# A change to a kernel

A Trainium2 kernel in raw Bass. Each change is traced through the code before it is run; then its result is given, and at the end why.

## The inputs

From the reference program:

~~~python
kernel_name = 'mk_perceiver_d2_seqx_r2_3ed189'
~~~

The reference program's inputs, by name, type and shape:

~~~text
x: float32 [8, 64, 512]
ctx_768: float32 [8, 1601, 384]
mask_BxS2_bk0: bool [8, 1601]
mask_BxS_bf1: bool [8, 64]
mask_BxS2_bf1: bool [8, 1601]
L0_xattn_ln_x_g: float32 [384]
L0_xattn_ln_x_b: float32 [384]
L0_xattn_ln_l_g: float32 [512]
L0_xattn_ln_l_b: float32 [512]
L0_xattn_qn_g: float32 [64]
L0_xattn_kn_g: float32 [64]
L0_xattn_Wq: float32 [512, 512]
L0_xattn_Wkv: float32 [1024, 384]
L0_xattn_Wlkv: float32 [1024, 512]
L0_xattn_Wo: float32 [512, 512]
L0_xattn_bo: float32 [512]
L0_attn_qkv_w: float32 [512, 1536]
L0_attn_qkv_b: float32 [1536]
L0_attn_out_w: float32 [512, 512]
L0_attn_out_b: float32 [512]
L0_ffn_Wg_s: float32 [1024, 512]
L0_ffn_Wu_s: float32 [1024, 512]
L0_ffn_Wd_s: float32 [512, 1024]
L0_ffn_Wg: float32 [8, 1024, 512]
L0_ffn_Wu: float32 [8, 1024, 512]
L0_ffn_Wd: float32 [8, 512, 1024]
L0_ffn_Wr: float32 [8, 512]
L0_ffn_rb: float32 [8]
L1_xattn_Wq: float32 [512, 128]
L1_xattn_Wk: float32 [384, 128]
L1_xattn_Wv: float32 [384, 512]
L1_xattn_W_film_in: float32 [512, 1024]
L1_xattn_b_film_in: float32 [1024]
L1_xattn_W_film_out: float32 [512, 1024]
L1_xattn_b_film_out: float32 [1024]
L1_xattn_g_norm_in: float32 [512]
L1_xattn_b_norm_in: float32 [512]
L1_xattn_g_norm_out: float32 [512]
L1_xattn_b_norm_out: float32 [512]
L1_xattn_g_ffn: float32 [512]
L1_xattn_b_ffn: float32 [512]
L1_xattn_W1: float32 [512, 2048]
L1_xattn_b1: float32 [2048]
L1_xattn_W2: float32 [2048, 512]
L1_xattn_b2: float32 [512]
L1_xattn_log_dt: float32 [512]
L1_xattn_A_re: float32 [512, 64]
L1_xattn_A_im: float32 [512, 64]
L1_xattn_C_re: float32 [512, 64]
L1_xattn_C_im: float32 [512, 64]
L1_xattn_D_skip: float32 [512]
L1_xattn_mod_gate: float32 []
L1_attn_wq: float32 [512, 512]
L1_attn_wk: float32 [512, 32]
L1_attn_wv: float32 [512, 32]
L1_attn_wo: float32 [512, 512]
L1_ffn_Wr: float32 [512, 8]
L1_ffn_W1: float32 [8, 512, 2048]
L1_ffn_W2: float32 [8, 2048, 512]
~~~

## The kernel

This version passes the check below. Parts that the changes do not touch are left out, as marked.

~~~python
from contextlib import ExitStack
import numpy as np
import concourse.bass as bass
from concourse import mybir
ALU = mybir.AluOpType
ACT = mybir.ActivationFunctionType
AXX = mybir.AxisListType.X
F32 = mybir.dt.float32
F32R = mybir.dt.float32r
BF16 = mybir.dt.bfloat16
U8 = mybir.dt.uint8
P = 128
NB, SEQ, D = 8, 64, 512
TOK = NB * SEQ
NT = TOK // P
KD = D // P
CTX, DC = 1601, 384
# ... lines 18 to 20 left out
CT = CFULL + 1
KEYS = CTX + SEQ
EPS = 1e-5
MASKED = -1e30
FIRST = 1
class Steps:
    def __init__(self, eng, sem, base=0):
        self.eng, self.sem, self.n, self.base = eng, sem, 0, base
    def did(self, ins):
        ins.then_inc(self.sem, 1)
        self.n += 1
    def wait(self):
        self.eng.wait_ge(self.sem, self.base + self.n)
# ... lines 34 to 37 left out
class Core:
    def __init__(self, nc, ctx, dram, out, debug):
        self.nc, self.dram, self.out, self.debug = nc, dram, out, debug
        self.ident = ctx.enter_context(nc.sbuf_tensor("ident", [P, P], F32))
        self.eps = ctx.enter_context(nc.sbuf_tensor("eps", [P, 1], F32))
        self.zero = ctx.enter_context(nc.sbuf_tensor("zero", [P, 1, 1], F32))
        self.kern = ctx.enter_context(nc.sbuf_tensor("kern", [P, KD, SEQ], F32))
# ... lines 45 to 49 left out
class Stage:
# ... lines 51 to 60 left out
    def sb(self, name, shape, dt=F32):
        return self.ctx.enter_context(self.nc.sbuf_tensor(f"{self.name}_{name}", shape, dt))
    def ps(self, name, shape, dt=F32):
        return self.ctx.enter_context(self.nc.psum_tensor(f"{self.name}_{name}", shape, dt))
    def sem(self, name):
        self.sems.append(self.nc.alloc_semaphore(f"{self.name}_{name}"))
        return self.sems[-1]
# ... lines 68 to 76 left out
class Norm:
# ... lines 78 to 84 left out
        self.own, self.inverted = s.sem(f"{name}_own"), s.sem(f"{name}_inverted")
    def on_vector(self, dve, src, dst, turn=0):
# ... lines 87 to 93 left out
        dve.reciprocal(self.rstd[:], self.rstd[:]).then_inc(self.inverted, 1)
# ... lines 95 to 108 left out
def transpose_tokens(pe, turned_psum, src, ident, ready, filled, drained=None, n=NT):
    pe.wait_ge(*ready)
    for t in range(n):
        if drained is not None and t >= 2:
            pe.wait_ge(drained, t - 1)
        for k in range(KD):
            last = pe.transpose(turned_psum[t % 2][:, k, :], src[:, t, k * P:(k + 1) * P], ident)
        last.then_inc(filled, 1)
def xattn0_queries(g, q_T, kl_T):
    nc, d = g.nc, g.dram
    with Stage(nc, "a1") as s:
# ... lines 120 to 131 left out
        turned = [s.ps(f"turned{i}", [P, KD, P]) for i in range(2)]
        proj = [s.ps(f"proj{i}", [P, D]) for i in range(2)]
        back = [s.ps(f"back{i}", [P, KD, P]) for i in range(2)]
# ... lines 135 to 150 left out
        def _(dve):
# ... lines 152 to 164 left out
            for n in range(2 * NT):
# ... lines 166 to 168 left out
                dve.tensor_reduce(ss[:, n % 2, :], sq[:, n % 2, :].rearrange("p (h c) -> p h c", h=8),
                                  AXX, ALU.add).then_inc(summed, 1)
# ... lines 171 to 174 left out
                if n < NT:
                    own.did(ins)
                    own.wait()
                    ins = dve.tensor_tensor(h, h, qk[:].unsqueeze(1).to_broadcast([P, 8, 64]), ALU.mult)
                ins.then_inc(heads_made, 1)
        def put_back(act, n):
# ... lines 181 to 183 left out
            act.activation(dst[:, :, t * P:(t + 1) * P], back[n % 2][:], ACT.Copy).then_inc(back_out, 1)
# ... lines 185 to 199 left out
        def _(pe):
            transpose_tokens(pe, turned, g.hn, g.ident[:], (norm.normed, 2 * NT), turned_full, turned_out)
            pe.wait_ge(turned_out, NT)
            for n in range(2 * NT + 1):
# ... lines 204 to 211 left out
                if n >= 1:
# ... lines 213 to 216 left out
                    for k in range(KD):
                        last = pe.transpose(back[m % 2][:, k, :], heads[:, m % 2, k * P:(k + 1) * P], g.ident[:])
                    last.then_inc(back_full, 1)
def xattn0_context(g, q_T, kl_T, latent_probs):
    nc, d = g.nc, g.dram
    PAIRS = 4
    PER_RING = CT * 2 + PAIRS * 4
# ... lines 224 to 228 left out
    with Stage(nc, "a2") as s:
# ... lines 230 to 250 left out
        total = s.sb("total", [P, 2])
        inv = s.sb("inv", [P, 2])
        probs_T = s.sb("probs_T", [P, CT, D])
        mixed = s.sb("mixed", [P, KC, D])
        wk = mixed
        ring = [s.ps(f"ring{i}", [P, 4, P]) for i in range(3)]
        ks = [s.ps(f"ks{i}", [P, D]) for i in range(2)]
        mix = [s.ps(f"mix{i}", [P, D]) for i in range(KC)]
# ... lines 259 to 264 left out
        ring_full, ring_out = s.sem("ring_full"), s.sem("ring_out")
# ... lines 266 to 271 left out
        row_top, exped, probs_ready = s.sem("row_top"), s.sem("exped"), s.sem("probs_ready")
# ... lines 273 to 318 left out
        def _(pool):
# ... lines 320 to 327 left out
            with pool.Fori(0, NB // 2) as i:
                for par in range(2):
                    b = i * 2 + par
                    for n, (lo, hi) in enumerate(GROUPS):
# ... lines 332 to 338 left out
                        pool.tensor_tensor(part, part, gain[0:m].unsqueeze(1).to_broadcast([m, hi - lo, DC]),
                                           ALU.mult).then_inc(pool_own, 1)
                        pool.wait_ge(pool_own, b * PER + (n + 3))
                        pool.tensor_tensor(part, part, bias[0:m].unsqueeze(1).to_broadcast([m, hi - lo, DC]),
# ... lines 343 to 346 left out
                    pool.tensor_scalar(mask[:, 0:CTX], mask8[:, par, :], -MASKED, MASKED, ALU.mult,
# ... lines 348 to 355 left out
        def _(dve):
# ... lines 357 to 378 left out
            def normalise_group(own, b, par, n):
# ... lines 380 to 382 left out
                own.did(dve.reciprocal(rstd[0:m, lo:hi], rstd[0:m, lo:hi]))
# ... lines 384 to 388 left out
            def sum_squares(b, par, t):
                m, i = size(t), (par * CT + t) % 2
                dve.wait_ge(squared, b * CT + (t + 1))
                dve.tensor_reduce(ss[0:m, i, :], keys[0:m, i, :].rearrange("p (h c) -> p h c", h=8),
                                  AXX, ALU.add).then_inc(summed, 1)
# ... lines 394 to 401 left out
            def take_scores(own, b, par, pair, c):
# ... lines 403 to 406 left out
                dve.tensor_tensor_reduce(out=probs[:, pair % 2, lo:hi], in0=ks[(par * PER_KS + n) % 2][:, 0:hi - lo],
                                         in1=mask[:, lo:hi], scale=1.0, scalar=-3e38, op0=ALU.add, op1=ALU.max,
                                         accum_out=top4[:, pair % 2, c:c + 1]).then_inc(ks_out, 1)
            def scale_probs(own, b, pair):
                dve.wait_ge(exped, b * PAIRS + (pair + 1))
                own.did(dve.reciprocal(inv[:, pair % 2:pair % 2 + 1], total[:, pair % 2:pair % 2 + 1]))
# ... lines 413 to 415 left out
            with dve.Fori(0, NB // 2) as i:
                for par in range(2):
# ... lines 418 to 433 left out
                    for pair in range(PAIRS):
# ... lines 435 to 439 left out
                        dve.tensor_reduce(neg_top[:, pair % 2:pair % 2 + 1], top4[:, pair % 2, :], AXX, ALU.max,
# ... lines 441 to 444 left out
        def _(act):
# ... lines 446 to 449 left out
            act.activation(wk_high[:], wk[:], ACT.Copy).then_inc(wk_high_ready, 1)
            def put_context(b, par, t):
# ... lines 452 to 457 left out
                act.activation(xn_T[:, (par * CT + t) % 2, :, 0:m], ring[(par * PER_RING + n) % 3][:, 0:KC, 0:m],
                               ACT.Copy).then_inc(ring_out, 1)
                if t % 2 == 0:
                    act.wait_ge(ring_out, b * PER_RING + (n + 1 + 3))
                    act.activation(xn_high[:, (par * CT + t) % 2, :, 0:m], xn_T[:, (par * CT + t) % 2, :, 0:m],
                                   ACT.Copy).then_inc(high_ready, 1)
# ... lines 464 to 480 left out
            def put_keys(b, par, t):
                m, n = size(t), turn(t, 1)
                act.wait_ge(ring_full, b * PER_RING + (n + 1) + FIRST)
                act.activation(k_T[:, :, t * P:t * P + m], ring[(par * PER_RING + n) % 3][:, :, 0:m],
                               ACT.Copy).then_inc(ring_out, 1)
            def exponentials(b, pair):
                act.wait_ge(row_top, b * PAIRS + (pair + 1))
                act.activation(probs[:, pair % 2, :], probs[:, pair % 2, :], ACT.Exp,
                               bias=neg_top[:, pair % 2:pair % 2 + 1],
                               accum_out=total[:, pair % 2:pair % 2 + 1]).then_inc(exped, 1)
            def put_probs(b, par, pair):
                for q in range(4):
                    n = 2 * CT + pair * 4 + q
                    bank = ring[(par * PER_RING + n) % 3]
                    act.wait_ge(ring_full, b * PER_RING + (n + 1) + FIRST)
                    cols = slice(pair * P, (pair + 1) * P)
                    if q < 3:
                        act.activation(probs_T[:, 4 * q:4 * q + 4, cols], bank[:], ACT.Copy).then_inc(ring_out, 1)
                    else:
                        act.activation(probs_T[0:CLAST, CFULL, cols], bank[0:CLAST, 0, :], ACT.Copy)
                        act.activation(latent_probs[:, bass.ds(b, 1), cols], bank[0:SEQ, 1, :].unsqueeze(1),
                                       ACT.Copy).then_inc(ring_out, 1)
            def put_mixed(b):
                act.wait_ge(mix_stored, b * (16 * KC) + FIRST)
                for f in range(KC):
                    act.wait_ge(mix_full, b * KC + (f + 1))
                    act.activation(mixed[:, f, :], mix[f][:], ACT.Copy).then_inc(mix_out, 1)
# ... lines 508 to 531 left out
        def _(pe):
# ... lines 533 to 535 left out
            def turn_context(b, par, t):
# ... lines 537 to 540 left out
                for k in range(KC):
                    last = pe.transpose(ring[(par * PER_RING + n) % 3][:, k, 0:m], xn[0:m, par, t, k * P:(k + 1) * P],
                                        g.ident[0:m, 0:m])
# ... lines 544 to 552 left out
            def turn_keys(b, par, t):
# ... lines 554 to 556 left out
                for k in range(4):
                    last = pe.transpose(ring[(par * PER_RING + n) % 3][:, k, 0:m],
                                        keys[0:m, (par * CT + t) % 2, k * P:(k + 1) * P], g.ident[0:m, 0:m])
                last.then_inc(ring_full, 1)
            def scores(b, par, pair):
# ... lines 562 to 566 left out
            def turn_probs(b, par, pair):
                pe.wait_ge(probs_ready, b * PAIRS + (pair + 1))
                for q in range(4):
                    n = 2 * CT + pair * 4 + q
                    bank = ring[(par * PER_RING + n) % 3]
                    pe.wait_ge(ring_out, b * PER_RING + (n + 1))
                    if q < 3:
                        for j in range(4):
                            t = 4 * q + j
                            last = pe.transpose(bank[:, j, :], probs[:, pair % 2, t * P:(t + 1) * P], g.ident[:])
                    else:
                        pe.transpose(bank[0:CLAST, 0, :], probs[:, pair % 2, CFULL * P:CTX], g.ident[:])
                        last = pe.transpose(bank[0:SEQ, 1, :], probs[:, pair % 2, CTX:KEYS], g.ident[:])
                    last.then_inc(ring_full, 1)
            with pe.Fori(0, NB // 2) as i:
                for par in range(2):
# ... lines 583 to 592 left out
                    scores(b, par, 0)
                    for pair in range(PAIRS):
                        if pair + 1 < PAIRS:
                            scores(b, par, pair + 1)
                        turn_probs(b, par, pair)
                    pe.wait_ge(ring_out, b * PER_RING + (PER_RING + 3))
                    for f in range(KC):
                        pe.wait_ge(mix_out, b * KC + FIRST)
                        for t in range(CT):
                            m = size(t)
                            last = pe.matmul(mix[f][:], xn[0:m, par, t, f * P:(f + 1) * P], probs_T[0:m, t, :],
                                             start=(t == 0), stop=(t == CT - 1))
                        last.then_inc(mix_full, 1)
def xattn0_output(g, latent_probs):
    nc, d = g.nc, g.dram
    with Stage(nc, "a3") as s:
# ... lines 609 to 614 left out
        o_T = s.sb("o_T", [P, 4, TOK])
        proj = [s.ps(f"proj{i}", [P, D]) for i in range(2)]
        heads = [s.ps(f"heads{i}", [P, TOK]) for i in range(2)]
# ... lines 618 to 630 left out
        def _(pool):
            pool.wait_ge(w_in, 64)
            pool.tensor_tensor(g.x[:], g.x[:], bo[:].unsqueeze(1).to_broadcast([P, NT, D]),
                               ALU.add).then_inc(biased, 1)
        @block.tensor
        def _(pe):
# ... lines 637 to 661 left out
            for t in range(NT):
                if t >= 2:
                    pe.wait_ge(y_out, t - 1)
                for k in range(KD):
                    last = pe.matmul(proj[t % 2][:], o_T[:, k, t * P:(t + 1) * P], wo[:, k, :],
# ... lines 667 to 669 left out
        def _(act):
            for b in range(NB):
                act.wait_ge(v_full, b + 1)
                act.activation(lat_v[:, b, :], proj[b % 2][0:SEQ, :], ACT.Copy).then_inc(v_out, 1)
            for pair in range(4):
                act.wait_ge(heads_full, pair + 1)
                act.activation(o_T[:, pair, :], heads[pair % 2][:], ACT.Copy).then_inc(heads_out, 1)
        @block.vector
        def _(dve):
            dve.wait_ge(biased, 1)
            for t in range(NT):
                dve.wait_ge(y_full, t + 1)
                dve.tensor_tensor(g.x[:, t, :], proj[t % 2][:], g.x[:, t, :], ALU.add).then_inc(y_out, 1)
def causal_attention(g, name, w_dram, n_k, rope, v_dram, v_cols, wo_dram, bias_dram, scale):
    nc, d = g.nc, g.dram
    H, HD = 16, 32
    NQK = 4 + n_k
    NPROJ = NQK * (2 if rope else 1)
    with Stage(nc, name) as s:
        w = s.sb("w", [P, KD, NPROJ * P])
# ... lines 690 to 702 stand in the diff
            cos = s.sb("cos", [P, TOK])
            sin = s.sb("sin", [P, TOK])
        else:
# ... lines 706 to 718 stand in the diff
        dve_own = s.sem("dve_own")
        block = s.block()
# ... lines 721 to 727 stand in the diff
            sp.dma_start(w[:], d[w_dram]).then_inc(w_in, 16)
            sp.dma_start(wv[:], d[v_dram]).then_inc(w_in, 16)
            sp.dma_start(wo[:], d[wo_dram]).then_inc(w_in, 16)
            if rope:
                sp.dma_start(cos[:], d["rope_cos"]).then_inc(w_in, 16)
                sp.dma_start(sin[:], d["rope_sin"]).then_inc(w_in, 16)
            else:
# ... lines 735 to 750 stand in the diff
                                   ALU.add).then_inc(biased, 1)
        @block.vector
        def _(dve):
            own = Steps(dve, dve_own)
            norm.on_vector(dve, g.x, g.hn)
            dve.wait_ge(w_in, W_IN)
            if rope:
                for n in range(NQK):
                    u = R_PROJ + 2 * n
                    dve.wait_ge(ring_full, u + 1)
                    own.did(dve.tensor_tensor(qk_T[:, n, :], flat(ring[u % 4]), cos[:], ALU.mult))
                    own.wait()
                    dve.sem_inc(ring_out, 1)
                    dve.wait_ge(ring_full, u + 2)
                    own.did(dve.tensor_tensor(half[:], flat(ring[(u + 1) % 4]), sin[:], ALU.mult))
                    own.wait()
                    dve.sem_inc(ring_out, 1)
                    dve.tensor_tensor(qk_T[:, n, :], qk_T[:, n, :], half[:], ALU.add).then_inc(heads_ready, 1)
                    dve.wait_ge(heads_ready, n + 1)
            else:
                for n in range(NQK):
                    u = R_PROJ + n
                    dve.wait_ge(ring_full, u + 1)
                    own.did(dve.tensor_scalar(qk_T[:, n, :], flat(ring[u % 4]), bias[:, n:n + 1], None, ALU.add))
                    own.wait()
                    dve.sem_inc(ring_out, 1)
            for t in range(NT):
                u = R_V + t
                dve.wait_ge(ring_full, u + 1)
                part = flat(ring[u % 4])[:, 0:v_cols]
                if rope:
                    own.did(dve.tensor_copy(v[:, t, :], part))
                else:
                    own.did(dve.tensor_tensor(v[:, t, :], part, bias_v[:], ALU.add))
# ... lines 785 to 811 stand in the diff
                dve.wait_ge(ring_full, R_Y + t + 1)
                dve.tensor_tensor(g.x[:, t, :], flat(ring[(R_Y + t) % 4]), g.x[:, t, :], ALU.add).then_inc(x_out, 1)
        @block.scalar
        def _(act):
            norm.on_scalar(act, g.eps[:])
# ... lines 817 to 834 stand in the diff
            for t in range(NT):
                for k in range(KD):
                    last = pe.transpose(ring[t][:, k, :], g.hn[:, t, k * P:(k + 1) * P], g.ident[:])
                last.then_inc(ring_full, 1)
            pe.wait_ge(w_in, W_IN)
            for n in range(NPROJ):
                u = R_PROJ + n
                pe.wait_ge(ring_out, max(u - 3, NT))
                col = (n // 2 + n % 2 * NQK) if rope else n
                for k in range(KD):
                    last = pe.matmul(flat(ring[u % 4]), w[:, k, col * P:(col + 1) * P], g.hT[:, k, :],
                                     start=(k == 0), stop=(k == KD - 1))
                last.then_inc(ring_full, 1)
            for t in range(NT):
                u = R_V + t
                pe.wait_ge(ring_out, u - 3)
                for k in range(KD):
                    last = pe.matmul(flat(ring[u % 4])[:, 0:v_cols], g.hT[:, k, t * P:(t + 1) * P], wv[:, k, :],
                                     start=(k == 0), stop=(k == KD - 1))
                last.then_inc(ring_full, 1)
# ... lines 855 to 890 stand in the diff
                for k in range(KD):
                    last = pe.matmul(flat(ring[u % 4]), o_T[:, k, t * P:(t + 1) * P], wo[:, k, :],
                                     start=(k == 0), stop=(k == KD - 1))
                last.then_inc(ring_full, 1)
def flat(bank):
    return bank[:].rearrange("p k n -> p (k n)")
E_N = 8
TOP = 2
def choose(dve, own, probs, above, equal, before, rank, chosen):
    mine = probs[:].unsqueeze(3).to_broadcast([P, NT, E_N, E_N])
    other = probs[:].unsqueeze(2).to_broadcast([P, NT, E_N, E_N])
    own.did(dve.tensor_tensor(above[:], other, mine, ALU.is_gt))
    own.did(dve.tensor_tensor(equal[:], other, mine, ALU.is_equal))
    own.wait()
    flat_equal = equal[:].rearrange("p t e f -> p t (e f)")
    own.did(dve.tensor_tensor(flat_equal, flat_equal, before[:].unsqueeze(1).to_broadcast([P, NT, E_N * E_N]),
# ... lines 907 to 910 left out
    own.did(dve.tensor_reduce(rank[:], above[:], AXX, ALU.add))
# ... lines 912 to 916 left out
def shared_and_routed_experts(g):
# ... lines 918 to 925 left out
    with Stage(nc, "c") as s:
# ... lines 927 to 931 left out
        before = s.sb("before", [P, E_N * E_N])
# ... lines 933 to 944 left out
        up = [s.ps(f"up{i}", [P, TOK]) for i in range(4)]
        y = [s.ps(f"y{i}", [P, D]) for i in range(NT)]
# ... lines 947 to 993 left out
        def _(dve):
# ... lines 995 to 1004 left out
            for t in range(NT):
                dve.wait_ge(h_high_ready, t + 1)
                r = slice(t * P, (t + 1) * P)
# ... lines 1008 to 1010 left out
            dve.tensor_tensor(probs[:], up[3][:, 0:NT * E_N].rearrange("p (t e) -> p t e", t=NT),
                              bias[:].unsqueeze(1).to_broadcast([P, NT, E_N]), ALU.add).then_inc(biased, 1)
# ... lines 1013 to 1036 left out
        def _(act):
            norm.on_scalar(act, g.eps[:])
            for t in range(NT):
                act.wait_ge(turned_full, t + 1)
                act.activation(g.hT[:, :, t * P:(t + 1) * P], y[t][:].rearrange("p (k n) -> p k n", k=KD),
                               ACT.Copy).then_inc(turned_out, 1)
            for t in range(NT):
                act.wait_ge(turned_out, t + 1)
                act.activation(h_high[:, :, t * P:(t + 1) * P], g.hT[:, :, t * P:(t + 1) * P],
                               ACT.Copy).then_inc(h_high_ready, 1)
            def split(e, m):
                act.wait_ge(w_in[m % LANDING], e * (16 * FC // LANDING) + (m // LANDING + 1) * 16)
                act.wait_ge(down_done, nth(e, m, BEGIN - SPLIT)) if not (isinstance(e, int) and e == 0) else None
                act.activation(w_high[:, m % SPLIT], arrived[:, m % LANDING], ACT.Copy).then_inc(high_ready, 1)
# ... lines 1051 to 1055 left out
            def gate(e, m, more):
# ... lines 1057 to 1064 left out
                act.activation(hidden_high[:, i, :], hidden[:, i, :], ACT.Copy).then_inc(hidden_high_ready, 1)
            in_chunks(act, gate, lambda e: None, lambda: ss.waves_on_scalar(act))
        @block.tensor
        def _(pe):
            pe.sem_inc(down_done, BEGIN)
            pe.wait_ge(norm.normed, NT)
            for t in range(NT):
                for k in range(KD):
                    last = pe.transpose(y[t][:, k * P:(k + 1) * P], g.hn[:, t, k * P:(k + 1) * P], g.ident[:])
# ... lines 1074 to 1082 left out
            def wide(e, m):
# ... lines 1084 to 1086 left out
                for part, bank, signal in ((GATE, up[i], gate_full), (UP, up[2 + i], up_full)):
                    for k in range(KD):
                        r = slice(k * P, (k + 1) * P)
                        last = product(pe, bank[:], (w_high[:, m % SPLIT, part, r], w_low[:, m % SPLIT, part, r]),
                                       (h_high[:, k, :], h_low[:, k, :]), k, KD - 1)
                    last.then_inc(signal, 1)
            def down(e, m):
# ... lines 1094 to 1097 left out
                for t in range(NT):
                    r = slice(t * P, (t + 1) * P)
# ... lines 1100 to 1108 left out
def capacity_experts(g):
# ... lines 1110 to 1116 left out
    with Stage(nc, "f") as s:
# ... lines 1118 to 1120 left out
        before = s.sb("before", [P, E_N * E_N])
        slots = s.sb("slots", [P, CAP])
        earlier = s.sb("earlier", [P, NT, TOK])
# ... lines 1124 to 1143 left out
        acc = [s.ps(f"acc{t}", [P, D]) for t in range(NT)]
        ring = [s.ps(f"ring{i}", [P, 512]) for i in range(2)]
        side = [s.ps(f"side{i}", [P, 512]) for i in range(2)]
# ... lines 1147 to 1150 left out
        exped, gates_ready, rows_full, rows_out = (s.sem("exped"), s.sem("gates_ready"), s.sem("rows_full"),
# ... lines 1152 to 1154 left out
        ring_full, ring_out = s.sem("ring_full"), s.sem("ring_out")
# ... lines 1156 to 1174 left out
        def _(pool):
# ... lines 1176 to 1183 left out
            pool.affine_select(out=earlier[:], in_=earlier[:], compare_op=ALU.is_gt, fill=0.0, base=0,
                               pattern=[[P, NT], [-1, TOK]], channel_multiplier=1).then_inc(pool_own, 1)
        @block.vector
        def _(dve):
# ... lines 1188 to 1195 left out
            own.did(dve.tensor_reduce(stat[:], logits, AXX, ALU.max))
            own.wait()
            dve.tensor_tensor(probs[:], logits, stat[:].unsqueeze(2).to_broadcast([P, NT, E_N]),
                              ALU.subtract).then_inc(centred, 1)
            dve.wait_ge(exped, 1)
            own.did(dve.tensor_reduce(stat[:], probs[:], AXX, ALU.add))
            own.wait()
            own.did(dve.reciprocal(stat[:], stat[:]))
            own.wait()
            own.did(dve.tensor_tensor(probs[:], probs[:], stat[:].unsqueeze(2).to_broadcast([P, NT, E_N]), ALU.mult))
# ... lines 1206 to 1254 left out
        def _(act):
# ... lines 1256 to 1258 left out
            for t in range(NT):
                act.wait_ge(turned_full, t + 1)
                act.activation(g.hT[:, :, t * P:(t + 1) * P], acc[t][:].rearrange("p (k n) -> p k n", k=KD),
                               ACT.Copy).then_inc(turned_out, 1)
            act.wait_ge(centred, 1)
            act.activation(probs[:], probs[:], ACT.Exp).then_inc(exped, 1)
            act.wait_ge(pool_own, 5)
            for e in range(E_N):
                act.wait_ge(rows_full, e + 1)
                act.activation(gate_rows[:, e, :], acc[e % NT][:], ACT.Copy).then_inc(rows_out, 1)
            with act.Fori(0, E_N) as e:
                for n, (lo, hi) in enumerate(TRIPLES):
                    act.wait_ge(ring_full, e * N_RING + (n + 1))
                    act.activation(hidden[:, lo:hi, :], ring[n % 2][:, 0:(hi - lo) * CAP]
                                   .rearrange("p (m n) -> p m n", m=hi - lo), ACT.Relu).then_inc(ring_out, 1)
                for j, (lo, hi) in enumerate(((0, 3), (3, 4))):
                    n = len(TRIPLES) + j
                    act.wait_ge(ring_full, e * N_RING + (n + 1))
                    act.activation(y_T[:, lo:hi, :], ring[n % 2][:, 0:(hi - lo) * CAP]
                                   .rearrange("p (m n) -> p m n", m=hi - lo), ACT.Copy).then_inc(ring_out, 1)
        @block.tensor
        def _(pe):
# ... lines 1281 to 1283 left out
            for t in range(NT):
                for k in range(KD):
                    last = pe.transpose(acc[t][:, k * P:(k + 1) * P], g.hn[:, t, k * P:(k + 1) * P], g.ident[:])
# ... lines 1287 to 1295 left out
            for e in range(E_N):
                if e >= NT:
                    pe.wait_ge(rows_out, e - NT + 1)
                for t in range(NT):
                    last = pe.transpose(acc[e % NT][:, t * P:(t + 1) * P], gate[:, t, e:e + 1].to_broadcast([P, P]),
                                        g.ident[:])
# ... lines 1302 to 1306 left out
            with pe.Fori(0, E_N) as e:
# ... lines 1308 to 1317 left out
                for j in range(2):
                    m = P if j == 0 else REST
                    pe.wait_ge(side_out, e * N_SIDE + (1 + j) + FIRST)
                    for t in range(NT):
                        last = pe.transpose(side[j][0:m, t * P:(t + 1) * P], pick_gate[:, t, j * P:j * P + m],
                                            g.ident[:])
# ... lines 1324 to 1326 left out
                for n, (lo, hi) in enumerate(TRIPLES):
                    pe.wait_ge(ring_out, e * N_RING + (n - 1 if n >= 2 else 0) + FIRST)
                    for m in range(lo, hi):
                        for k in range(KD):
                            last = pe.matmul(ring[n % 2][:, (m - lo) * CAP:(m - lo + 1) * CAP],
# ... lines 1332 to 1335 left out
                for j, (lo, hi) in enumerate(((0, 3), (3, 4))):
                    n = len(TRIPLES) + j
                    pe.wait_ge(ring_out, e * N_RING + len(TRIPLES) + FIRST)
                    for m in range(lo, hi):
                        for k in range(FC):
                            last = pe.matmul(ring[n % 2][:, (m - lo) * CAP:(m - lo + 1) * CAP],
# ... lines 1342 to 1345 left out
                for j in range(2):
                    m = P if j == 0 else REST
                    pe.wait_ge(side_out, e * N_SIDE + (3 + j) + FIRST)
                    for k in range(KD):
                        last = pe.transpose(side[j][0:m, k * P:(k + 1) * P], y_T[:, k, j * P:j * P + m], g.ident[:])
# ... lines 1351 to 1362 left out
class StateSpace:
# ... lines 1364 to 1374 left out
        self.loaded, self.own = s.sem("ss_loaded"), s.sem("ss_own")
# ... lines 1376 to 1384 left out
    def steps_on_scalar(self, act):
        act.wait_ge(self.loaded, 96)
        act.activation(self.dt[:], self.dt[:], ACT.Exp).then_inc(self.dt_ready, 1)
    def waves_on_scalar(self, act):
        v = self.v
        act.wait_ge(self.phased, 1)
        act.activation(v["er"][:], v["ar"][:], ACT.Exp).then_inc(self.waved, 1)
        act.activation(v["rs"][:], v["rs"][:], ACT.Sin).then_inc(self.waved, 1)
        act.activation(v["rc"][:], v["rc"][:], ACT.Sin).then_inc(self.waved, 1)
    def on_vector(self, dve):
        dve.wait_ge(self.inverse_in, 1)
        dve.reciprocal(self.v["t2"][:], self.v["t2"][:]).then_inc(self.inverse_out, 1)
    def on_gpsimd(self, pool):
        v, inp, own = self.v, self.inp, Steps(pool, self.own)
# ... lines 1399 to 1407 left out
        dt = self.dt[:].unsqueeze(2).to_broadcast([P, KD, S4])
# ... lines 1409 to 1447 left out
        for c in range(KD):
            one = [P, 1, S4]
            wr, wi = v["wr"][:, c:c + 1, :], v["wi"][:, c:c + 1, :]
            tt(re[:, 0:1, :], v["rs"][:, c:c + 1, :], self.g.zero[:].to_broadcast(one), ALU.add)
            tt(im[:, 0:1, :], v["rc"][:, c:c + 1, :], self.g.zero[:].to_broadcast(one), ALU.add)
            h = 1
            while h < SEQ:
                br, bi = wr.to_broadcast([P, h, S4]), wi.to_broadcast([P, h, S4])
# ... lines 1456 to 1475 left out
def xattn1_context(g, c_T):
    nc, d = g.nc, g.dram
    HD, HEADS, ROUNDS = 32, 4, 4
# ... lines 1479 to 1481 left out
    BUFS = 3
# ... lines 1483 to 1485 left out
    with Stage(nc, "d2") as s:
# ... lines 1487 to 1498 left out
        scores = s.sb("scores", [P, 2 * BUFS, CTX])
# ... lines 1500 to 1503 left out
        total = s.sb("total", [P, 2 * BUFS])
        share = s.sb("share", [P, 2, SEQ])
        mean_T = s.sb("mean_T", [P, CT, SEQ])
        ring = [s.ps(f"ring{i}", [P, 4, P]) for i in range(2)]
# ... lines 1508 to 1515 left out
        ring_full, ring_out = s.sem("ring_full"), s.sem("ring_out")
        ks_full, ks_out = s.sem("ks_full"), s.sem("ks_out")
        picked, exped, probs_ready, share_ready = (s.sem("picked"), s.sem("exped"), s.sem("probs_ready"),
# ... lines 1519 to 1545 left out
        def _(pool):
# ... lines 1547 to 1550 left out
            pool.tensor_tensor(stack[:], g.ident[:, 0:SEQ], g.ident[:, SEQ:P], ALU.add).then_inc(pool_own, 1)
# ... lines 1552 to 1567 left out
            def step(b, par, turn, last):
                for r in range(2):
                    if r == 1 and not last:
                        prepare(b + 2, (par + 2) % BUFS, turn + (par + 2) // BUFS)
                    pool.wait_ge(exped, b * 2 + (r + 1))
# ... lines 1573 to 1579 left out
        def _(dve):
# ... lines 1581 to 1599 left out
            def shares(b, par):
                own = Steps(dve, dve_own, 2)
                dve.wait_ge(exped, b * 2 + 2)
# ... lines 1603 to 1648 left out
        def _(act):
# ... lines 1650 to 1652 left out
            for t in range(NT):
                act.wait_ge(ring_full, t + 1)
                act.activation(g.hT[:, :, t * P:(t + 1) * P], ring[t % 2][:], ACT.Copy).then_inc(ring_out, 1)
            act.wait_ge(q_full, 1)
            act.activation(q_T[:], ks[0][:], ACT.Copy).then_inc(q_out, 1)
# ... lines 1658 to 1660 left out
            def put_context(b, tiles):
                for t in tiles:
# ... lines 1663 to 1666 left out
                    act.activation(context_T[:, t // 4 % 2, :, t % 4 * P:t % 4 * P + m], ring[t % 2][:, 0:KC, 0:m],
                                   ACT.Copy).then_inc(ring_out, 1)
# ... lines 1669 to 1672 left out
            def put_keys(b, c):
                lo, hi = CHUNKS[c]
                act.wait_ge(ks_full, b * PER_KS + (c + 1))
                act.activation(k_T[:, lo:hi], ks[c % 3][:, 0:hi - lo], ACT.Copy).then_inc(ks_out, 1)
            def put_scores(b, par):
                for n in range(8):
# ... lines 1679 to 1681 left out
                    act.activation(scores[:, 2 * par + r, lo:hi], ks[(4 + n) % 3][:, 0:hi - lo],
                                   ACT.Copy).then_inc(ks_out, 1)
            def exponentials(b, par, r):
# ... lines 1685 to 1687 left out
                act.activation(neg_top[:, i:i + 1], best[:, i, 0:1], ACT.Copy, scale=-SCALE).then_inc(act_own, 1)
                act.wait_ge(act_own, 1)
                top = neg_top[:, i:i + 1]
                act.activation(best_exp[:], best[:, i, :], ACT.Exp, bias=top, scale=SCALE,
                               accum_out=total[:, i:i + 1]).then_inc(act_own, 1)
                act.activation(scores[:, i, :], scores[:, i, :], ACT.Exp, bias=top, scale=SCALE).then_inc(act_own, 1)
                act.activation(left[:, r, :], left[:, r, :], ACT.Exp, bias=top, scale=SCALE).then_inc(act_own, 1)
                act.wait_ge(act_own, 4)
                act.sem_inc(exped, 1)
            def step(b, par, turn, last):
# ... lines 1698 to 1702 left out
                for j in range(2):
                    act.wait_ge(mean_full, b * 2 + (j + 1) + FIRST)
                    if j == 0:
                        act.activation(mean_T[:, 0:8, :], mean[0][:], ACT.Copy).then_inc(mean_out, 1)
                    else:
                        act.activation(mean_T[:, 8:CFULL, :], mean[1][:, 0:CFULL - 8, :],
                                       ACT.Copy).then_inc(mean_out, 1)
                        act.activation(mean_T[0:CLAST, CFULL, :], mean[1][0:CLAST, CFULL - 8, :],
                                       ACT.Copy).then_inc(mean_out, 1)
# ... lines 1712 to 1714 left out
                act.activation(c_T[:, :, bass.ds(b * SEQ, SEQ)], mix[:], ACT.Copy).then_inc(mix_out, 1)
# ... lines 1716 to 1798 left out
def film_and_mlp(g, c_T):
# ... lines 1800 to 1802 left out
    with Stage(nc, "d3") as s:
# ... lines 1804 to 1824 left out
        ring = [s.ps(f"ring{i}", [P, TOK]) for i in range(4)]
# ... lines 1826 to 1830 left out
        masked, gates_ready = s.sem("masked"), s.sem("gates_ready")
        ring_full, ring_out = s.sem("ring_full"), s.sem("ring_out")
# ... lines 1833 to 1858 left out
        def _(dve):
            own = Steps(dve, own_dve)
            dve.wait_ge(v_in, V_IN)
            for k in range(KC):
                dve.tensor_tensor(c_T[:, k, :], c_T[:, k, :], mask8[:], ALU.mult).then_inc(masked, 1)
# ... lines 1864 to 1932 left out
        def _(act):
            norm.on_scalar(act, g.eps[:])
            for m in range(KD):
                act.wait_ge(ring_full, m + 1)
                act.activation(value_T[:, m, :], ring[m % 4][:], ACT.Copy).then_inc(ring_out, 1)
            act.wait_ge(gates_ready, 2)
            for n in range(2 * KD):
                bias = vecs["b_film_in" if n < KD else "b_film_out"]
                if n == KD + BY_TENSOR:
                    for i in range((KD - BY_TENSOR) * SEQ):
# ... lines 1943 to 1945 left out
                        act.activation(diag[:, i % 4, :], g.ident[:], ACT.Copy,
                                       scale=g.kern[:, k, l:l + 1]).then_inc(diag_ready, 1)
                if n >= 2:
                    act.wait_ge(film_used, n - 1)
                for j in range(2):
                    u = R_IN + 2 * n + j
                    act.wait_ge(ring_full, u + 1)
                    act.activation(film[:, n % 2, j, :], ring[u % 4][:], ACT.Identity,
                                   bias=bias[:, j * KD + n % KD:j * KD + n % KD + 1],
                                   scale=vecs["mod_gate"][:, 0:1]).then_inc(ring_out, 1)
# ... lines 1956 to 1963 left out
        def _(pe):
            pe.wait_ge(w_v_in, 16)
            pe.wait_ge(masked, KC)
# ... lines 1967 to 2052 left out
def load_x(g):
    nc = g.nc
    with Stage(nc, "i") as s:
# ... lines 2056 to 2062 left out
        def _(pool):
# ... lines 2064 to 2067 left out
            pool.memset(g.ident[:], 0.0).then_inc(cleared, 1)
# ... lines 2069 to 2106 left out
def layout(inputs):
# ... lines 2108 to 2154 left out
    cols = []
# ... lines 2156 to 2177 left out
~~~

## The check

Each version is built for the chip and then run in the instruction-level simulator with its race detector on. The run must end, and the outputs must be finite and agree with the reference within bounds. A version can fail by a data race, a semaphore race, a deadlock, NaN or inf, wrong values, a read of memory that it has not written, or a refusal by the build. The simulator fills memory that was never written with NaN and refuses most reads of bytes that still belong to an earlier tile.

## Change 1, to the kernel above

~~~diff
--- before.py
+++ after.py
@@ -690,13 +690,15 @@
         wv = s.sb("wv", [P, KD, v_cols])
         wo = s.sb("wo", [P, KD, D])
         norm = Norm(s)
-        causal = s.sb("causal", [P, P])
+        square = s.sb("square", [P, P])
+        causal = s.sb("causal", [P, SEQ])
         qk_T = s.sb("qk_T", [P, NQK, TOK])
         v = s.sb("v", [P, NT, v_cols])
-        scores = s.sb("scores", [P, 4, 4, P])
-        top = s.sb("top", [P, H])
-        total = s.sb("total", [P, H])
-        probs_T = s.sb("probs_T", [P, H, P])
+        v_swapped = s.sb("v_swapped", [P, NT, v_cols])
+        scores = s.sb("scores", [P, 2, H, SEQ])
+        top = s.sb("top", [P, 2, H])
+        total = s.sb("total", [P, 2, H])
+        probs_T = s.sb("probs_T", [P, 2, 8, P])
         o_T = s.sb("o_T", [P, 4, TOK])
         if rope:
             half = s.sb("half", [P, TOK])
@@ -706,13 +708,13 @@
             bias = s.sb("bias", [P, NQK])
             bias_v = s.sb("bias_v", [P, v_cols])
             bias_o = s.sb("bias_o", [P, D])
-        bank = [s.ps(f"bank{i}", [P, 4, P]) for i in range(4)]
+        bank = [s.ps(f"bank{i}", [P, 2, 4, SEQ]) for i in range(4)]
         ring = [s.ps(f"ring{i}", [P, 4, P]) for i in range(4)]
         w_in = s.sem("w_in")
         mask_made = s.sem("mask_made")
         ring_full, ring_out = s.sem("ring_full"), s.sem("ring_out")
         heads_ready = s.sem("heads_ready")
-        v_ready = s.sem("v_ready")
+        v_ready, v_moved = s.sem("v_ready"), s.sem("v_moved")
         scores_full, masked, centred = s.sem("scores_full"), s.sem("masked"), s.sem("centred")
         exped, probs_ready, probs_turned = s.sem("exped"), s.sem("probs_ready"), s.sem("probs_turned")
         o_full, o_out, biased, x_out = s.sem("o_full"), s.sem("o_out"), s.sem("biased"), s.sem("x_out")
@@ -721,7 +723,7 @@
         R_PROJ = NT
         R_V = R_PROJ + NPROJ
         R_TILE = R_V + NT
-        R_Y = R_TILE + 5 * NT
+        R_Y = R_TILE + 4 * NT
         W_IN = 16 * (5 if rope else 6)
         @block.sync
         def _(sp):
@@ -735,16 +737,20 @@
                 sp.dma_start(bias[:], d[bias_dram + "_qk"]).then_inc(w_in, 16)
                 sp.dma_start(bias_v[:], rows(d[bias_dram + "_v"])).then_inc(w_in, 16)
                 sp.dma_start(bias_o[:], rows(d[bias_dram + "_o"])).then_inc(w_in, 16)
+            sp.wait_ge(v_ready, 1)
+            sp.dma_start(v_swapped[0:SEQ, :, :], v[SEQ:P, :, :]).then_inc(v_moved, 16)
+            sp.dma_start(v_swapped[SEQ:P, :, :], v[0:SEQ, :, :]).then_inc(v_moved, 16)
         @block.gpsimd
         def _(pool):
-            pool.memset(causal[:], 0.0).then_inc(mask_made, 1)
+            pool.memset(square[:], 0.0).then_inc(mask_made, 1)
             pool.wait_ge(mask_made, 1)
-            pool.affine_select(out=causal[:], in_=causal[:], compare_op=ALU.is_ge, fill=MASKED, base=0,
+            pool.affine_select(out=square[:], in_=square[:], compare_op=ALU.is_ge, fill=MASKED, base=0,
                                pattern=[[-1, P]], channel_multiplier=1).then_inc(mask_made, 1)
             pool.wait_ge(mask_made, 2)
-            pool.memset(causal[SEQ:P, 0:SEQ], MASKED).then_inc(mask_made, 1)
+            pool.tensor_copy(causal[0:SEQ, :], square[0:SEQ, 0:SEQ]).then_inc(mask_made, 1)
+            pool.tensor_copy(causal[SEQ:P, :], square[SEQ:P, SEQ:P]).then_inc(mask_made, 1)
             if not rope:
-                pool.wait_ge(mask_made, 3)
+                pool.wait_ge(mask_made, 4)
                 pool.wait_ge(norm.normed, NT)
                 pool.wait_ge(w_in, W_IN)
                 pool.tensor_tensor(g.x[:], g.x[:], bias_o[:].unsqueeze(1).to_broadcast([P, NT, D]),
@@ -785,27 +791,34 @@
                 own.wait()
                 dve.sem_inc(ring_out, 1)
             dve.sem_inc(v_ready, 1)
-            dve.wait_ge(mask_made, 3)
-            for t in range(NT):
-                if t >= 1:
-                    dve.wait_ge(ring_full, R_TILE + 5 * (t - 1) + 4)
+            dve.wait_ge(mask_made, 4)
+            def centre(t):
+                if t >= 2:
+                    dve.wait_ge(ring_full, R_TILE + 4 * (t - 2) + 2)
+                dve.wait_ge(scores_full, t // 2 + 1)
                 for i in range(4):
-                    dve.wait_ge(scores_full, 4 * t + i + 1)
-                    dve.tensor_tensor(scores[:, i, :, :], bank[i][:], causal[:].unsqueeze(1).to_broadcast([P, 4, P]),
-                                      ALU.add).then_inc(masked, 1)
+                    dve.tensor_tensor(scores[:, t % 2, 4 * i:4 * i + 4, :], bank[i][:, t % 2, :, :],
+                                      causal[:].unsqueeze(1).to_broadcast([P, 4, SEQ]), ALU.add).then_inc(masked, 1)
                 dve.wait_ge(masked, 4 * t + 4)
-                by_head = scores[:].rearrange("p i c k -> p (i c) k")
-                own.did(dve.tensor_reduce(top[:], by_head, AXX, ALU.max))
+                own.did(dve.tensor_reduce(top[:, t % 2, :], scores[:, t % 2, :, :], AXX, ALU.max))
                 own.wait()
-                dve.tensor_tensor(by_head, by_head, top[:].unsqueeze(2).to_broadcast([P, H, P]),
+                dve.tensor_tensor(scores[:, t % 2, :, :], scores[:, t % 2, :, :],
+                                  top[:, t % 2, :].unsqueeze(2).to_broadcast([P, H, SEQ]),
                                   ALU.subtract).then_inc(centred, 1)
+            def divide(t):
                 dve.wait_ge(exped, t + 1)
-                own.did(dve.tensor_reduce(total[:], by_head, AXX, ALU.add))
+                own.did(dve.tensor_reduce(total[:, t % 2, :], scores[:, t % 2, :, :], AXX, ALU.add))
                 own.wait()
-                own.did(dve.reciprocal(total[:], total[:]))
+                own.did(dve.reciprocal(total[:, t % 2, :], total[:, t % 2, :]))
                 own.wait()
-                dve.tensor_tensor(by_head, by_head, total[:].unsqueeze(2).to_broadcast([P, H, P]),
+                dve.tensor_tensor(scores[:, t % 2, :, :], scores[:, t % 2, :, :],
+                                  total[:, t % 2, :].unsqueeze(2).to_broadcast([P, H, SEQ]),
                                   ALU.mult).then_inc(probs_ready, 1)
+            centre(0)
+            for t in range(NT):
+                if t + 1 < NT:
+                    centre(t + 1)
+                divide(t)
             if not rope:
                 dve.wait_ge(biased, 1)
             for t in range(NT):
@@ -817,18 +830,26 @@
             for t in range(NT):
                 act.wait_ge(ring_full, t + 1)
                 act.activation(g.hT[:, :, t * P:(t + 1) * P], ring[t % 4][:], ACT.Copy).then_inc(ring_out, 1)
-            for t in range(NT):
+            def exponentiate(t):
                 act.wait_ge(centred, t + 1)
-                act.activation(scores[:], scores[:], ACT.Exp, scale=scale).then_inc(exped, 1)
-                if t >= 1:
-                    act.wait_ge(ring_full, R_TILE + 5 * t)
-                for i in range(4):
-                    u = R_TILE + 5 * t + i
+                act.activation(scores[:, t % 2, :, :], scores[:, t % 2, :, :], ACT.Exp,
+                               scale=scale).then_inc(exped, 1)
+            exponentiate(0)
+            for t in range(NT):
+                if t + 1 < NT:
+                    exponentiate(t + 1)
+                if t >= 2:
+                    act.wait_ge(ring_full, R_TILE + 4 * (t - 2) + 4)
+                for j in range(2):
+                    u = R_TILE + 4 * t + j
                     act.wait_ge(ring_full, u + 1)
-                    act.activation(probs_T[:, 4 * i:4 * i + 4, :], ring[u % 4][:], ACT.Copy).then_inc(ring_out, 1)
-                u = R_TILE + 5 * t + 4
-                act.wait_ge(ring_full, u + 1)
-                act.activation(o_T[:, :, t * P:(t + 1) * P], ring[u % 4][:], ACT.Copy).then_inc(ring_out, 1)
+                    act.activation(probs_T[:, t % 2, 4 * j:4 * j + 4, :], ring[u % 4][:],
+                                   ACT.Copy).then_inc(ring_out, 1)
+                u = R_TILE + 4 * t + 2
+                act.wait_ge(ring_full, u + 2)
+                for cp in range(2):
+                    act.activation(o_T[:, cp::2, t * P:(t + 1) * P], ring[(u + cp) % 4][:, 0:2, :],
+                                   ACT.Copy).then_inc(ring_out, 1)
         @block.tensor
         def _(pe):
             pe.wait_ge(norm.normed, NT)
@@ -855,36 +876,48 @@
             pe.wait_ge(ring_out, R_TILE)
             if rope:
                 pe.wait_ge(heads_ready, NQK)
-            def tile_scores(t):
-                tok = slice(t * P, (t + 1) * P)
-                for i in range(4):
-                    if t >= 1:
-                        pe.wait_ge(masked, 4 * (t - 1) + i + 1)
-                    r = slice(HD * i, HD * i + HD)
+            def pair_scores(pair):
+                if pair >= 1:
+                    pe.wait_ge(masked, 8 * pair)
+                for t in (2 * pair, 2 * pair + 1):
                     for c in range(4):
                         key = 4 + (c if n_k == 4 else 0)
-                        last = pe.matmul(bank[i][:, c, :], qk_T[r, c, tok], qk_T[r, key, tok], start=True, stop=True)
-                    last.then_inc(scores_full, 1)
-            tile_scores(0)
-            for t in range(NT):
-                if t + 1 < NT:
-                    tile_scores(t + 1)
+                        for b in range(2):
+                            rows_b = slice(b * SEQ, b * SEQ + SEQ)
+                            tok = slice(t * P + b * SEQ, t * P + b * SEQ + SEQ)
+                            for i in range(4):
+                                r = slice(HD * i, HD * i + HD)
+                                last = pe.matmul(bank[i][rows_b, t % 2, c, :], qk_T[r, c, tok], qk_T[r, key, tok],
+                                                 start=True, stop=True)
+                last.then_inc(scores_full, 1)
+            pair_scores(0)
+            pair_scores(1)
+            for t in range(NT):
                 pe.wait_ge(probs_ready, t + 1)
-                for i in range(4):
-                    u = R_TILE + 5 * t + i
+                for j in range(2):
+                    u = R_TILE + 4 * t + j
                     pe.wait_ge(ring_out, u - 3)
-                    for c in range(4):
-                        last = pe.transpose(ring[u % 4][:, c, :], scores[:, i, c, :], g.ident[:])
+                    for m in range(4):
+                        pair = scores[:, t % 2, 8 * j + 2 * m:8 * j + 2 * m + 2, :]
+                        last = pe.transpose(ring[u % 4][:, m, :], pair.rearrange("p h k -> p (h k)"), g.ident[:])
                     last.then_inc(ring_full, 1)
-                u = R_TILE + 5 * t + 4
+                u = R_TILE + 4 * t + 2
                 pe.wait_ge(ring_out, u)
-                for c in range(4):
+                if t == 0:
+                    pe.wait_ge(v_moved, 32)
+                for half_c in range(2):
                     for i in range(4):
-                        h = c * 4 + i
-                        vh = v[:, t, h * HD:(h + 1) * HD] if v_cols > HD else v[:, t, :]
-                        last = pe.matmul(ring[u % 4][i * HD:(i + 1) * HD, c, :], vh, probs_T[:, i * 4 + c, :],
-                                         start=True, stop=True)
-                last.then_inc(ring_full, 1)
+                        for b in range(2):
+                            for cp in range(2):
+                                h = (2 * half_c + cp) * 4 + i
+                                at = slice(cp * SEQ, cp * SEQ + SEQ)
+                                tok = slice(b * SEQ, b * SEQ + SEQ)
+                                cols = slice(h * HD, (h + 1) * HD) if v_cols > HD else slice(0, HD)
+                                values = v if cp == b else v_swapped
+                                last = pe.matmul(ring[(u + cp) % 4][i * HD:(i + 1) * HD, half_c, tok],
+                                                 values[at, t, cols], probs_T[at, t % 2, 2 * i + half_c, tok],
+                                                 start=True, stop=True)
+                last.then_inc(ring_full, 2)
             pe.wait_ge(ring_out, R_Y)
             for t in range(NT):
                 u = R_Y + t
~~~

### Trace

1. The diff, hunk by hunk.
- Buffers: new `square` [P,P] and `v_swapped`; `causal` [P,64]; `scores` [P,2,16,64]; `top`, `total` [P,2,16]; `probs_T` [P,2,8,128].
- PSUM `bank` becomes [P,2,4,64]; new semaphore `v_moved`.
- `R_Y = R_TILE + 4 * NT`.
- SP: two SBUF-to-SBUF DMAs swap the partition halves of `v`.
- Pool: mask built in `square`, two copies into `causal`; `mask_made` reaches 4.
- DVE: `centre`/`divide`, pipelined on `t % 2`.
- ACT: `exponentiate`, two `probs_T` copies and two `o_T` copies per tile.
- PE: `pair_scores`, 8 transposes per tile, 32 output matmuls ending in `then_inc(ring_full, 2)`.

2. Space. A `bank` is 2·4·64·4 = 2048 B, so 4 banks plus 4 ring banks make 8. `scores` and `probs_T` stay 8 KiB each; `v_swapped` adds at most 4·512·4 = 8 KiB. The SBUF total cannot be formed from the printed lines. R_TILE = 4 + NPROJ + 4, with NPROJ 5, 8, 10 or 16; the call sites are left out. Below R = R_TILE, NT = 4.

3. Mask. `tensor_copy(causal[0:SEQ, :], square[0:SEQ, 0:SEQ])` and the copy on partitions 64..127 follow `wait_ge(mask_made, 2)`. Input and output use the same partitions, both in SBUF. Partition p ≥ 64, column j takes `square[p, 64+j]`, kept when p−64 ≥ j: causal within a sequence. Both copies increment; DVE waits for 4, the total, which only both together reach.

4. `v_swapped`. `dve.sem_inc(v_ready, 1)` comes after the last `own.wait()` of the `v` loop, so `v` is complete. SP waits for it. Two DMAs share `v_moved`, and PE waits for 32, the full count, at t = 0 before the first read. They write disjoint halves, which together cover the tensor.

5. Score matmuls. `bank[i][rows_b, t % 2, c, :]` with operands `qk_T[r, ...]`, r = 32i..32i+32: K = 32, M = 64, N = 64, output starting at partition 0 or 64. Do different row tiles share a bank? Row tile i writes only `bank[i]`. Every matmul has `start=True, stop=True`, so clearing bits over the bank harms no open group, and earlier data stays. `scores_full` rises once per pair, on the last matmul; the Trainium skill (TensorE: Matmul & The Clock Gate) states that matmuls finish in program order, so one increment suffices.

6. Bank reuse. `pair_scores(1)` waits `masked >= 8`. `centre(0)` gives 1..4, `centre(1)` gives 5..8, so all reads of pair 0 are done. Can DVE reach `centre(1)` without PE progress? Order: centre(0), centre(1), divide(0), centre(2), divide(1), centre(3), divide(2), divide(3). `centre(1)` has no ring wait and needs `scores_full >= 1`. `centre(2)` and `centre(3)` wait `scores_full >= 2`. PE writes no bank after pair 1, so no read overlaps a write.

7. `scores` slot reuse. `centre(2)` overwrites slot 0 after `ring_full >= R+2`, both transpose groups of tile 0, which waited `probs_ready >= 1`. `centre(3)` waits R+6, the transposes of tile 1. `top` slot 0 was last read by the subtract of tile 0, ordered through `centred`, `exped`, `probs_ready`. `total` slot 0 in `divide(2)` follows `centre(2)`'s wait as well.

8. Ring counts. Per tile `ring_full` gains 1+1+2 and `ring_out` 2+2; R_Y = R+16 matches, and `wait_ge(ring_out, R_Y)` is the total. At t = 1, j = 0 PE writes slot R mod 4 after `ring_out >= R+1` (read of that slot in tile 0); j = 1 needs R+2. The output matmuls at t = 1 wait R+6, covering both `probs_T` copies of tile 1 and the `o_T` reads of tile 0 (R+3, R+4). ACT waits `ring_full >= u+2` = R+4t+4. The value R+4t+3 is skipped by the double increment; DVE waits R+2, R+6, R+17.., ACT waits R+4t+1, +2, +4: none falls on it. `probs_T` slot t%2 is rewritten at t = 2 after R+4, at t = 3 after R+8.

9. Deadlock? ACT order: exp0, exp1, copies 0, exp2, copies 1, exp3, copies 2, copies 3. exp2 needs `centre(2)`, which needs PE transposes of tile 0 only. Copies 1 need `divide(1)`, after `centre(2)`, needing exp1. exp3 needs `centre(3)`, needing the transposes of tile 1, which wait `ring_out` R+1, R+2 from copies 0. Copies 2 need `divide(2)` after `centre(3)`. No cycle forms.

10. Output matmuls and banks. `at = cp*64` sets the row tile; the output goes to `ring[(u + cp) % 4]`, so rows 0..63 write one bank and rows 64..127 the next. The Trainium skill (PSUM — Partial Sum Buffer) forbids different row tiles writing one bank together; here each has its own. Before tile 0 those two slots were written by full-row transposes or projections, separated by `ring_out` waits. Neighbours: the transposes of tile t+1 go to slots R, R+1 mod 4, not R+2, R+3. ACT reads R+2, R+3 while PE writes R, R+1: different banks. ACT's reads of `ring[...][:, 0:2, :]` are covered by i 0..3, half_c 0..1, b 0..1.

11. Values. `scores` index s = 4i + c holds chunk c, rows i, that is head h = 4c + i. Transpose (j, m) takes s = 8j+2m, +1 into `probs_T` index q = 4j+m: partition = (s%2)·64 + key, column = query token. With q = 2i + half_c, s = 4i + 2·half_c + cp, so c = 2·half_c + cp and h = (2·half_c+cp)·4 + i, as written. For i = 3, half_c = 1, cp = 1: q = 7, s = 15, h = 15. Values must be sequence b's keys at partitions `at`: cp = b takes `v`; cp = 0, b = 1 takes `v_swapped[0:64]` = `v[64:128]`; cp = 1, b = 0 takes `v_swapped[64:128]` = `v[0:64]`. `o_T[:, cp::2, ...]` places half_c at chunk cp + 2·half_c = c. The rearranged pair is 128 contiguous elements. Each row keeps its diagonal score, so `total` is nonzero.

12. Removed waits. The per-bank `scores_full` and `masked` waits are replaced as in step 6; the old `ring_full, R_TILE + 5 * t` guard on `probs_T` by step 8. `o_T` regions are disjoint per tile and read after `ring_out >= R_Y`.

13. Weighing. No fault follows from the printed lines. The riskiest new accesses are PE's second write of the four banks, closed by `pe.wait_ge(masked, 8 * pair)`, and the two row tiles of the output matmuls, closed by `ring[(u + cp) % 4]`. Remaining doubt: whether the build accepts an increment of 2 on a matmul, where the Trainium skill (Trainium Kernel Development and Optimization) lists compute increments of 1, and the SBUF total. The version is expected to pass.

Verdict before the run: it passes the check (chance of passing: 77 in 100).

### Result

The version passed the check. It also gave the right result on a Trainium2 chip.

## Why change 1 passed

A near version failed with a data race:

~~~text
PsumBankConflict: PSUM bank conflict (core 0): PE WRITE(b_bank0) and the earlier PE WRITE(b_bank0) both use PSUM bank 0, partitions 0-31, and nothing orders them: the earlier instruction is PE instruction #2833 and engine PE is only synchronized with PE instructions through #2832. PSUM collision: two Tensor Engine matmuls from different row tiles (stationary operands at SBUF partitions 0 and 32, tiling mode 32x64) write the same PSUM bank quadrant (partitions 0-63 and 0-63) without ordering. The PE array runs different row tiles of one tiling mode concurrently; on trn2 this is NRT error 1004 (PSUM_COLLISION) at 4 or more fp32 columns per matmul and silently wrong sums at 1-2 columns.
[cut]
~~~

From that version to this one (the hunks that bear on the fault; 2 others are left out):

~~~diff
--- before.py
+++ after.py
@@ -709,5 +709,5 @@
             bias_v = s.sb("bias_v", [P, v_cols])
             bias_o = s.sb("bias_o", [P, D])
-        bank = [s.ps(f"bank{i}", [P, 8, SEQ]) for i in range(4)]
+        bank = [s.ps(f"bank{i}", [P, 2, 4, SEQ]) for i in range(4)]
         ring = [s.ps(f"ring{i}", [P, 4, P]) for i in range(4)]
         w_in = s.sem("w_in")
@@ -795,10 +795,10 @@
             def centre(t):
                 if t >= 2:
-                    dve.wait_ge(ring_full, R_TILE + 3 * (t - 2) + 2)
-                for j in range(2):
-                    dve.wait_ge(scores_full, 2 * t + j + 1)
-                    dve.tensor_tensor(scores[:, t % 2, 8 * j:8 * j + 8, :], bank[t % 2 * 2 + j][:],
-                                      causal[:].unsqueeze(1).to_broadcast([P, 8, SEQ]), ALU.add).then_inc(masked, 1)
-                dve.wait_ge(masked, 2 * t + 2)
+                    dve.wait_ge(ring_full, R_TILE + 4 * (t - 2) + 2)
+                dve.wait_ge(scores_full, t // 2 + 1)
+                for i in range(4):
+                    dve.tensor_tensor(scores[:, t % 2, 4 * i:4 * i + 4, :], bank[i][:, t % 2, :, :],
+                                      causal[:].unsqueeze(1).to_broadcast([P, 4, SEQ]), ALU.add).then_inc(masked, 1)
+                dve.wait_ge(masked, 4 * t + 4)
                 own.did(dve.tensor_reduce(top[:, t % 2, :], scores[:, t % 2, :, :], AXX, ALU.max))
                 own.wait()
@@ -875,24 +877,24 @@
             if rope:
                 pe.wait_ge(heads_ready, NQK)
-            def tile_scores(t):
-                for j in range(2):
-                    if t >= 2:
-                        pe.wait_ge(masked, 2 * (t - 2) + j + 1)
+            def pair_scores(pair):
+                if pair >= 1:
+                    pe.wait_ge(masked, 8 * pair)
+                for t in (2 * pair, 2 * pair + 1):
                     for c in range(4):
                         key = 4 + (c if n_k == 4 else 0)
-                        for i in (2 * j, 2 * j + 1):
-                            r = slice(HD * i, HD * i + HD)
-                            for b in range(2):
-                                rows_b = slice(b * SEQ, b * SEQ + SEQ)
-                                tok = slice(t * P + b * SEQ, t * P + b * SEQ + SEQ)
-                                last = pe.matmul(bank[t % 2 * 2 + j][rows_b, i % 2 * 4 + c, :], qk_T[r, c, tok],
-                                                 qk_T[r, key, tok], start=True, stop=True)
-                    last.then_inc(scores_full, 1)
-            tile_scores(0)
-            tile_scores(1)
+                        for b in range(2):
+                            rows_b = slice(b * SEQ, b * SEQ + SEQ)
+                            tok = slice(t * P + b * SEQ, t * P + b * SEQ + SEQ)
+                            for i in range(4):
+                                r = slice(HD * i, HD * i + HD)
+                                last = pe.matmul(bank[i][rows_b, t % 2, c, :], qk_T[r, c, tok], qk_T[r, key, tok],
+                                                 start=True, stop=True)
+                last.then_inc(scores_full, 1)
+            pair_scores(0)
+            pair_scores(1)
             for t in range(NT):
                 pe.wait_ge(probs_ready, t + 1)
                 for j in range(2):
-                    u = R_TILE + 3 * t + j
+                    u = R_TILE + 4 * t + j
                     pe.wait_ge(ring_out, u - 3)
                     for m in range(4):
@@ -900,22 +902,21 @@
                         last = pe.transpose(ring[u % 4][:, m, :], pair.rearrange("p h k -> p (h k)"), g.ident[:])
                     last.then_inc(ring_full, 1)
-                if t + 2 < NT:
-                    tile_scores(t + 2)
-                u = R_TILE + 3 * t + 2
+                u = R_TILE + 4 * t + 2
                 pe.wait_ge(ring_out, u)
                 if t == 0:
                     pe.wait_ge(v_moved, 32)
-                for c in range(4):
-                    at = slice(c % 2 * SEQ, c % 2 * SEQ + SEQ)
+                for half_c in range(2):
                     for i in range(4):
-                        h = c * 4 + i
-                        cols = slice(h * HD, (h + 1) * HD) if v_cols > HD else slice(0, HD)
                         for b in range(2):
-                            values = v if c % 2 == b else v_swapped
-                            last = pe.matmul(ring[u % 4][i * HD:(i + 1) * HD, c, b * SEQ:b * SEQ + SEQ],
-                                             values[at, t, cols],
-                                             probs_T[at, t % 2, 2 * i + c // 2, b * SEQ:b * SEQ + SEQ],
-                                             start=True, stop=True)
-                last.then_inc(ring_full, 1)
+                            for cp in range(2):
+                                h = (2 * half_c + cp) * 4 + i
+                                at = slice(cp * SEQ, cp * SEQ + SEQ)
+                                tok = slice(b * SEQ, b * SEQ + SEQ)
+                                cols = slice(h * HD, (h + 1) * HD) if v_cols > HD else slice(0, HD)
+                                values = v if cp == b else v_swapped
+                                last = pe.matmul(ring[(u + cp) % 4][i * HD:(i + 1) * HD, half_c, tok],
+                                                 values[at, t, cols], probs_T[at, t % 2, 2 * i + half_c, tok],
+                                                 start=True, stop=True)
+                last.then_inc(ring_full, 2)
             pe.wait_ge(ring_out, R_Y)
             for t in range(NT):
~~~

The narrow point is the score matmuls. Their stationary operand `qk_T[r, c, tok]` has `r = slice(HD * i, HD * i + HD)`, so i = 0..3 are four row tiles at SBUF partitions 0, 32, 64 and 96. The rule comes from the Trainium skill (PSUM — Partial Sum Buffer) and is repeated in the message: different row tiles of one tiling mode must not write one bank and quadrant without ordering.

The near version wrote `bank[t % 2 * 2 + j][rows_b, i % 2 * 4 + c, :]` for `i in (2 * j, 2 * j + 1)`. At t = 0, j = 0, row tiles 0 and 32 both write bank 0, partitions 0-63 for b = 0, with no wait between them. That matches the message: `b_bank0`, partitions 0 and 32, mode 32x64.

This version writes `bank[i][rows_b, t % 2, c, :]`, one bank per row tile, as the earlier kernel did with `bank[i][:, c, :]`. A bank holds two token tiles, and `pe.wait_ge(masked, 8 * pair)` guards its reuse.

The near version's output matmuls also sent both `at` halves into `ring[u % 4]`, likely a second conflict of the same kind (not reached in that run). `ring[(u + cp) % 4]` separates them here. The chip run gave the right result.

The trace in hindsight. Step 5 decided it: "Row tile i writes only `bank[i]`", the very line the near version lacked. Step 10 closed the same risk for the output matmuls through `ring[(u + cp) % 4]`. 

Step 2 rested on left-out lines for NPROJ, `v_cols` and the SBUF total, and said so. Step 8's "mod 4" slots hold for any R_TILE, since each tile advances the ring by 4.

The result settles both doubts of step 13: the build accepted `then_inc(ring_full, 2)` on a matmul, although the Trainium skill lists compute increments of 1, and SBUF had room. Step 13 named bank reuse as a main risk, but the near run failed on row tiles of the score matmuls.

To carry over. When a change repacks small matmuls (K of 32 or 64) into PSUM, list for each matmul its stationary operand's start partition and its output bank. Matmuls from different row tiles of one tiling mode need different banks, or a wait or an explicit drain between them, wherever their output quadrants coincide.
